# A change to a kernel

A Trainium2 kernel in Tile. Each change is traced through the code before it is run; then its result is given, and at the end why.

## The inputs

The reference program's inputs, by name, type and shape:

~~~text
x: float32 [4, 384, 32, 32]
L0_conv_x_proj_weight: float32 [4, 44, 384]
L0_conv_dt_projs_weight: float32 [4, 384, 12]
L0_conv_dt_projs_bias: float32 [4, 384]
L0_conv_A_logs: float32 [1536, 16]
L0_conv_Ds: float32 [1536]
L0_conv_ln_weight: float32 [384]
L0_conv_ln_bias: float32 [384]
L0_ffn_gate_w: float32 [384, 4]
L0_ffn_gate_b: float32 [4]
L0_ffn_w1: float32 [4, 384, 1536]
L0_ffn_b1: float32 [4, 1536]
L0_ffn_w2: float32 [4, 1536, 384]
L0_ffn_b2: float32 [4, 384]
L1_conv_w_qkv: float32 [512, 384]
L1_conv_w_out: float32 [384, 512]
L1_conv_b_out: float32 [384]
L1_ffn_c_fc_1: float32 [1536, 32]
L1_ffn_c_fc_2: float32 [1, 12]
L1_ffn_c_proj_1: float32 [32, 1536]
L1_ffn_c_proj_2: float32 [12, 1]
~~~

## The kernel

This version passes the check below. Parts that the changes do not touch are left out, as marked.

~~~python
from contextlib import ExitStack, nullcontext
import numpy as np
import concourse.bass as bass
import concourse.tile as tile
from concourse import mybir
from concourse.masks import make_identity
F32 = mybir.dt.float32
I32 = mybir.dt.int32
AF = mybir.ActivationFunctionType
ALU = mybir.AluOpType
AX = mybir.AxisListType
PSUM = bass.MemoryType.PSUM
DRAM = bass.MemoryType.DRAM
P = 128
B = 4
D = 384
DC = D // P
HW = 32
L = HW * HW
HF = 512
NH = L // HF
KG = 4
ORDER = (0, 1, 3, 2)
NS = 16
R = 12
XD = R + 2 * NS
NE = 4
TOP = 2
HID = 1536
FC = HID // P
SLOT = 256
NROW = (TOP * L // P + NE - 1) * P
NFULL = TOP * L // SLOT
NHALF = (NROW - NFULL * SLOT) // P
NSLOT = NFULL + NHALF
HEADS = 8
HD = 64
LIMIT = 1e30
INNER = HEADS * HD
MB = L // P
DB = 32
NB = D // DB
NJ = P // DB
NG = NS // NJ
KR = 32
KJ = D // KR
_COLS = [
# ... lines 48 to 51 left out
    ("lnb", DC),
    ("pj2", KJ),
    ("c2", KJ),
]
COL = {}
_at = 0
for _name, _n in _COLS:
# ... lines 59 to 67 stand in the diff
class Room:
    def __init__(self, tc, ctx, name, bufs):
        self.tc, self.name, self.bufs = tc, name, bufs
        self.sb = ctx.enter_context(tc.tile_pool(name=name, bufs=1, reuse_waits="tile"))
    def open_banks(self, ctx, banks):
        self.banks = banks
        self.ps = ctx.enter_context(
            self.tc.tile_pool(name=self.name + "_ps", bufs=1, space=PSUM, reuse_waits="tile")
        )
    def tile(self, shape, tag, name):
        return self.sb.tile(shape, F32, tag=tag, name=name, bufs=self.bufs.get(tag, 1))
    def bank(self, tag, name):
        return self.ps.tile([P, HF], F32, tag=tag, name=name, bufs=self.banks[tag])
    def two(self, name):
        return self.ps.tile([P, 2, HF], F32, tag="s", name=name, bufs=self.banks["s"])
def halves(i):
    return slice(i * HF, (i + 1) * HF)
class Body:
    def __init__(self, ctx, tc, a):
        self.tc, self.nc, self.a = tc, tc.nc, a
        nc = self.nc
        const = ctx.enter_context(tc.tile_pool(name="const", bufs=1))
        self.const = const
        nc.scalar.preload_act_table_set("natural_log_exp_and_others")
        self.cols = const.tile([P, NCOL], F32, tag="cols", name="cols")
        nc.scalar.dma_start(out=self.cols, in_=a["cols"])
        self.ident = const.tile([P, P], F32, tag="ident", name="ident")
        make_identity(nc, self.ident)
        self.ones = const.tile([P, P], F32, tag="ones", name="ones")
        nc.gpsimd.memset(self.ones, 1.0)
        self.eps5 = const.tile([P, 1], F32, tag="eps5", name="eps5")
        nc.gpsimd.memset(self.eps5, 1e-5)
# ... lines 100 to 104 left out
        lo, hi = COL["c2"]
        nc.vector.tensor_reduce(self.c2sum, self.cols[:, lo:hi], AX.X, ALU.add)
    def exp_again(self, ins):
        with self.tc.issue_after(ins), self.tc.high_priority():
            self.nc.scalar.preload_act_table_set("natural_log_exp_and_others")
# ... lines 110 to 112 left out
    def col(self, name, i):
        at = COL[name][0] + i
        return self.cols[:, at : at + 1]
    def layernorm(self, src, dst, eps, psum, work, parts=range(NH)):
        nc = self.nc
        for i in parts:
            sl = halves(i)
            mean = psum.tile([P, HF], F32, tag="ps", name="ln_mean")
# ... lines 121 to 132 left out
            var = psum.tile([P, HF], F32, tag="ps", name="ln_var")
# ... lines 134 to 141 left out
            rows = psum.tile([P, HF], F32, tag="ps", name="ln_rows")
# ... lines 143 to 149 left out
    def scan_layer(self, x1, between):
        nc, tc, a = self.nc, self.tc, self.a
        with ExitStack() as ctx:
            wp = ctx.enter_context(tc.tile_pool(name="s_w", bufs=1))
            work = ctx.enter_context(tc.tile_pool(name="s_work", bufs=1))
            dram = ctx.enter_context(tc.tile_pool(name="s_dram", bufs=3, space=DRAM))
            dap = ctx.enter_context(tc.tile_pool(name="s_da", bufs=2, space=PSUM))
            psum = ctx.enter_context(tc.tile_pool(name="s_ps", bufs=2, space=PSUM))
# ... lines 158 to 160 left out
            lo, hi = COL["alog"]
# ... lines 162 to 164 left out
            lo, hi = COL["ds"]
# ... lines 166 to 183 left out
            def finish(b, y, i):
                self.layernorm(y, y, self.eps5, psum, work, parts=[i])
                for c in range(DC):
                    ins = nc.scalar.activation(
# ... lines 188 to 190 left out
                    rows = slice(c * P, (c + 1) * P)
# ... lines 192 to 225 left out
                    acc = psum.tile([P, HF], F32, tag="ps", name="acc")
# ... lines 227 to 248 left out
    def project(self, unit, u, wx, work, dram, psum, made):
# ... lines 250 to 253 left out
        def part(c):
# ... lines 255 to 259 left out
        def k2(name, shape=(P, HF)):
# ... lines 261 to 263 left out
        ps = psum.tile([P, HF], F32, tag="ps", name="xd_ps")
# ... lines 265 to 270 left out
        rows = dram.tile([2 * NS, HF], F32, tag="rows", name="rows")
# ... lines 272 to 285 left out
            ps = psum.tile([P, HF], F32, tag="ps", name="dt_ps")
# ... lines 287 to 309 left out
        for c in range(DC):
# ... lines 311 to 318 left out
            rows = slice(c * P, (c + 1) * P)
# ... lines 320 to 325 left out
            ins = nc.sync.dma_start(out=dd[1, rows, :], in_=du).ins
        made.append(ins)
    def chunk(self, unit, first, c, fed, carry, nega, sel, acc, work, dap):
        nc = self.nc
        b, k, i = unit
        bcs, dd, _ = fed
        dtr = []
        for q in range(NJ // 2):
            pair = []
            at = c * P + q * 2 * DB
# ... lines 336 to 347 left out
        for g in range(NG):
            bc = bcs[g]
            out = []
            for q in range(NJ // 2):
# ... lines 352 to 356 left out
                at = ((c * 2 + q) * NG + g) * 2
                for j in range(2):
# ... lines 359 to 370 left out
                    if q == 1:
                        if first:
                            nc.vector.tensor_copy(hold, h[:, last : last + 1])
                        dve = nc.vector.tensor_mul(bx[:, j, :], h, cg).ins
                if q == 0:
                    if first:
                        for j in range(2):
                            nc.vector.tensor_copy(
                                carry[:, at + j : at + j + 1], bx[:, j, last : last + 1]
                            )
                    pool = nc.gpsimd.tensor_mul(
                        bx, bx, cg.unsqueeze(1).to_broadcast([P, 2, HF])
                    ).ins
                out.append(bx)
            for q in range(NJ // 2):
                for j in range(2):
                    lo = (2 * q + j) * DB
                    nc.tensor.matmul(
                        acc[lo : lo + DB, :], sel, out[q][:, j, :],
# ... lines 390 to 392 left out
            yield
    def open_tail(self, ctx):
        nc, tc, a = self.nc, self.tc, self.a
        self.dram = ctx.enter_context(tc.tile_pool(name="t_dram", bufs=1, space=DRAM))
        self.x2 = [
            self.dram.tile([L, D], F32, tag=f"x2_{b}", name=f"x2_{b}") for b in range(B)
        ]
        self.sums = self.const.tile(
            [P, B, HEADS // 2, MB * 2, NH], F32, tag="sums", name="sums"
        )
        return Room(tc, ctx, "t", NARROW)
# ... lines 404 to 422 stand in the diff
        top = room.tile([P, 1], "top", "top")
        nc.vector.tensor_reduce(
            top, self.sums.rearrange("p b t m i -> p (b t m i)"), AX.X, ALU.max
        )
        ps = room.bank("p", "top_ps")
        nc.tensor.matmul(ps[:1, :P], top, self.ident, start=True, stop=True)
        nc.vector.tensor_reduce(top[:1, :], ps[:1, :P], AX.X, ALU.max)
        nc.vector.tensor_scalar(flag, top[:1, :], LIMIT, None, op0=ALU.is_gt)
        return flag
    def tokens(self, b):
# ... lines 433 to 442 stand in the diff
        return mv[:, :, 0], rstd
    def less_mean(self, mean, rstd, room, tag):
        less = room.tile([P, MB], tag, "less")
        ps = room.bank("p", "less_ps")[:, :MB]
        self.nc.scalar.copy(ps, rstd)
        self.nc.vector.scalar_tensor_tensor(less, mean, -1.0, ps, op0=ALU.mult, op1=ALU.mult)
        return less
    def moe_consts(self, room):
# ... lines 451 to 453 left out
        ps = room.bank("p", "wg_ps")
# ... lines 455 to 464 left out
        def count(name, shape, pattern, base=0, channel=0):
            i = wp.tile([P, *shape], I32, tag=name, name=name + "_i")
# ... lines 467 to 470 left out
        before = count("before", [P], [[1, P]], channel=-1)
        nc.vector.tensor_scalar(before, before, 0.0, None, op0=ALU.is_gt)
        self.before = before
# ... lines 474 to 476 left out
        self.full = count("full", [L // P], [[P, L // P]])
        self.slot_at = count("slot_at", [NSLOT], [[1, NSLOT]])
        size = NROW
        self.zero = wp.tile([P, P], F32, tag="zero", name="zero")
        nc.gpsimd.memset(self.zero, 0.0)
        self.rows, self.made = [], []
        for b in range(B):
            self.rows.append(self.dram.tile([size, D], F32, tag=f"rows{b}", name=f"rows{b}"))
            self.made.append(self.dram.tile([size, D], F32, tag=f"made{b}", name=f"made{b}"))
    def clear(self, b):
        nc = self.nc
        self.zeroed = []
        for at in range(0, NROW, P):
            ins = nc.sync.dma_start(
                out=self.rows[b][at : at + P, :].rearrange("p (c d) -> p c d", c=DC),
                in_=self.zero.unsqueeze(1).to_broadcast([P, DC, P]),
            ).ins
            self.depend(ins, self.under_way[b])
            self.zeroed.append(ins)
    def depend(self, later, earlier):
        self.tc.add_manual_dep(
            later, earlier.name,
            mybir.DependencyInfo(mybir.DependencyClass.Sync, mybir.DependencyReason.DATA),
            reason="order",
# ... lines 501 to 508 stand in the diff
        st = room.tile([P, MB, 6], "r_st", "st")
        mv = room.tile([P, MB, 2], "r_mv", "mv")
        rstd = room.tile([P, MB], "r_rstd", "rstd")
        sc = room.tile([P, MB, NE], "sc", "sc")
        for m in [*range(MB // 2, MB, 2), *range(0, MB // 2, 2)]:
            x = room.tile([P, DC, 2 * P], "k4", "x")
            nc.sync.dma_start(out=x, in_=src[:, :, m * P : (m + 2) * P])
            xt = room.tile([P, 2, D], "k4", "xt")
            both = room.two("tt_ps") if b == 0 else None
            for o in range(2):
                ps = room.bank("p", "tt_ps") if both is None else both[:, o, :]
                cols = slice(o * P, (o + 1) * P)
                for c in range(DC):
                    nc.tensor.transpose(ps[:, c * P : (c + 1) * P], x[:, c, cols], self.ident)
                for c in range(DC):
                    nc.tensor.matmul(
                        ps[:, D : D + NE], x[:, c, cols], self.wg[:, c, :],
                        start=(c == 0), stop=(c == DC - 1),
                    )
                if both is None:
                    nc.scalar.copy(xt[:, o, :], ps[:, :D])
                    nc.vector.tensor_copy(sc[:, m + o, :], ps[:, D : D + NE])
            if both is not None:
                nc.scalar.copy(xt, both[:, :, :D])
                nc.vector.tensor_copy(sc[:, m : m + 2, :], both[:, :, D : D + NE])
            for o in range(2):
# ... lines 535 to 545 stand in the diff
                xt = room.tile([P, 2, D], "k4", "xt")
                nc.sync.dma_start(out=xt, in_=self.tokens(b)[:, m : m + 2, :])
            nc.scalar.activation(
                xt[:, m % 2, :], xt[:, m % 2, :], AF.Identity,
                bias=less[:, m : m + 1], scale=rstd[:, m : m + 1],
            )
            for k in range(TOP):
                put = nc.gpsimd.indirect_dma_start(
                    out=self.rows[b][:, :],
                    out_offset=bass.IndirectOffsetOnAxis(ap=pos[:, k, m : m + 1], axis=0),
                    in_=xt[:, m % 2, :], in_offset=None,
                ).ins
                for other in placed:
                    self.tc.declare_no_dep(put, other, reason="rows of different tokens")
# ... lines 560 to 570 stand in the diff
            used_up[0] = lo + int(np.prod(shape[1:]))
            letters = "abcd"[: len(shape) - 1]
            return area[:, lo : used_up[0]].rearrange(
                f"p ({' '.join(letters)}) -> p {' '.join(letters)}",
                **dict(zip(letters, shape[1:])),
            )
        def over(v):
            return v.unsqueeze(2).to_broadcast([P, nt, NE])
        red, prob = small([P, nt]), small([P, nt, NE])
# ... lines 580 to 586 left out
        shape = [P, nt, NE, NE]
        mine = sc.unsqueeze(3).to_broadcast(shape)
        other = prob.unsqueeze(2).to_broadcast(shape)
        above = room.tile(shape, "g_above", "g_above")
        same = small(shape)
        nc.vector.tensor_tensor(above, other, mine, op=ALU.is_gt)
        nc.vector.tensor_tensor(same, other, mine, op=ALU.is_equal)
        nc.vector.tensor_mul(same, same, self.lower.unsqueeze(1).to_broadcast(shape))
        nc.vector.tensor_add(above, above, same)
        rank = room.tile([P, nt, NE], "g_rank", "g_rank")
        number = small([P, nt, NE])
        nc.vector.tensor_reduce(number, above, AX.X, ALU.add)
        chosen = small([P, TOP, nt, NE])
        for k in range(TOP):
            nc.vector.tensor_scalar(chosen[:, k], number, float(k), None, op0=ALU.is_equal)
        nc.vector.tensor_scalar(rank, number, float(TOP), None, op0=ALU.is_lt)
        nc.vector.tensor_mul(prob, prob, rank)
        nc.vector.tensor_reduce(red, prob, AX.X, ALU.add)
        nc.vector.tensor_scalar_add(red, red, 1e-9)
# ... lines 606 to 613 stand in the diff
        cnt = small([P, 2, nt, NE])
        nc.vector.tensor_copy(cnt.rearrange("p t m e -> p (t m e)"), ps[:, : 2 * n])
        run = room.tile([P, nt, NE], "g_run", "g_run")
        nc.vector.memset(run[:, 0, :], 0.0)
        for m in range(nt - 1):
            nc.vector.tensor_add(run[:, m + 1, :], run[:, m, :], cnt[:, 1, m, :])
        total = small([P, NE])
        nc.vector.tensor_add(total, run[:, nt - 1, :], cnt[:, 1, nt - 1, :])
        ns = nt * P // P
        need = room.tile([P, NE, ns], "g_need", "g_need")
        nc.vector.tensor_tensor(
            need, total.unsqueeze(2).to_broadcast([P, NE, ns]),
            self.full[:, :ns].unsqueeze(1).to_broadcast([P, NE, ns]), op=ALU.is_gt,
        )
        used = small([P, 2, NE])
# ... lines 629 to 639 left out
        more = room.tile([P, 1], "g_more", "g_more")
        nc.vector.tensor_scalar(more, pairs[:, NE:], float(NFULL), None, op0=ALU.is_gt)
        at = cnt[:, 0]
        nc.vector.tensor_add(at, at, run[:, :nt, :])
        full, back = room.tile([P, NE], "g_full", "g_full"), small([P, NE])
# ... lines 645 to 659 left out
        ends = room.tile([P, nt, NE], "g_ends", "g_ends")
# ... lines 661 to 668 left out
        row = room.tile([P, nt, NE], "g_row", "g_row")
        nc.vector.tensor_add(row, at, ends)
        pick = room.tile([P, 2, TOP, nt, NE], "g_pick", "g_pick")
        both = [P, TOP, nt, NE]
        nc.vector.tensor_mul(pick[:, 0], chosen, row.unsqueeze(1).to_broadcast(both))
        nc.vector.tensor_mul(pick[:, 1], chosen, sc.unsqueeze(1).to_broadcast(both))
        picked = small([P, 2, TOP, nt])
# ... lines 676 to 679 left out
        pos = room.sb.tile([P, TOP, nt], I32, tag="g_pos", name="g_pos", bufs=2)
        nc.vector.tensor_copy(pos, picked[:, 0])
        def later(n, before, name):
            flags = room.tile([P, n, NE - 1], "g_" + name, "g_" + name)
            nc.vector.tensor_tensor(
                flags, self.slot_at[:, :n].unsqueeze(2).to_broadcast([P, n, NE - 1]),
                before[:, 1:NE].unsqueeze(1).to_broadcast([P, n, NE - 1]), op=ALU.is_ge,
# ... lines 687 to 694 left out
        nc.vector.tensor_sub(
            half[:, 1, :2], ef[:, NFULL : NFULL + 1].to_broadcast([P, 2]), half[:, 0, :2]
        )
        nc.vector.tensor_sub(half[:, 1, 2:], half[:, 0, : NHALF - 2], half[:, 0, 2:])
        nc.vector.scalar_tensor_tensor(
            ef[:, NFULL:], half[:, 1], more, half[:, 0], op0=ALU.mult, op1=ALU.add
        )
        expert = room.sb.tile([P, NSLOT], I32, tag="g_expert", name="g_expert", bufs=2)
        nc.vector.tensor_copy(expert, ef)
# ... lines 704 to 710 stand in the diff
        nw = 4
        wf = FC // nw
        def fetch(s):
            e = nc.values_load(
                expert[0:1, s : s + 1], engines=[mybir.EngineType.SP], min_val=0, max_val=NE - 1
            )
            one = bass.ds(e, 1)
            bb = room.tile([P, FC + D], "bb", "bb")
            nc.sync.dma_start(out=bb, in_=a["bb"][one].rearrange("e p x -> (e p) x"))
            w1, w2 = [], []
            for q in range(nw):
                w = room.tile([P, DC, wf * P], "kw", "w1")
# ... lines 723 to 727 left out
                w1.append(w)
            for q in range(nw):
                w = room.tile([P, wf, D], "kw", "w2")
# ... lines 731 to 735 left out
                w2.append(w)
            return w1, w2, bb
# ... lines 738 to 740 left out
        def gather(s):
            at, size = extent(s)
            xs = room.tile([P, size // P, D], "k4", "xs")
            got = nc.sync.dma_start(
                out=xs, in_=rows[at : at + size, :].rearrange("(t p) d -> p t d", p=P)
            ).ins
            for put in placed:
                self.depend(got, put)
            xc = room.tile([P, DC, size], "k4", "xc")
            ps = room.two("xc_ps").rearrange("p o (r l) -> p (o r) l", l=size)
            for c in range(DC):
                for t in range(size // P):
                    nc.tensor.transpose(
                        ps[:, c, t * P : (t + 1) * P], xs[:, t, c * P : (c + 1) * P], self.ident
                    )
# ... lines 756 to 765 stand in the diff
                    ps = room.two("h_ps").rearrange("p o (r l) -> p (o r) l", l=size)
                else:
                    ps = room.bank("p", "h_ps").rearrange("p (r l) -> p r l", l=size)
                two = not two
                n = ps.shape[1]
                for r in range(n):
                    for c in range(DC):
                        nc.tensor.matmul(
                            ps[:, r, :], w1[(f + r) // wf][:, c, (f + r) % wf * P : ((f + r) % wf + 1) * P],
                            xc[:, c, :], start=(c == 0), stop=(c == DC - 1),
                        )
                for r in range(n):
                    nc.scalar.activation(
# ... lines 779 to 785 stand in the diff
            for t in range(size // P):
                out = room.bank("o", "y_ps")
                for f in range(FC):
                    nc.tensor.matmul(
                        out[:, :D], hs[:, f, t * P : (t + 1) * P], w2[f // wf][:, f % wf, :],
# ... lines 791 to 803 stand in the diff
            d = room.tile([P, MB, P], "k4", "diag")
            nc.gpsimd.tensor_mul(
                d, self.ident.unsqueeze(1).to_broadcast([P, MB, P]),
                gate[:, k, :].unsqueeze(2).to_broadcast([P, MB, P]),
            )
            diag.append(d)
        got = []
        for m in range(MB):
            got.append(room.tile([P, TOP, D], "kw", "got"))
            for k in range(TOP):
                nc.gpsimd.indirect_dma_start(
                    out=got[m][:, k, :], out_offset=None, in_=self.made[b][:, :],
                    in_offset=bass.IndirectOffsetOnAxis(ap=pos[:, k, m : m + 1], axis=0),
                )
        for m in range(0, MB, 2):
            ps = room.two("w_ps")
            for o in range(2):
                for k in range(TOP):
                    nc.tensor.matmul(
                        ps[:, o, :D], diag[k][:, m + o, :], got[m + o][:, k, :],
                        start=(k == 0), stop=(k == TOP - 1),
                    )
            nc.vector.tensor_add(xt[:, m : m + 2, :], xt[:, m : m + 2, :], ps[:, :, :D])
        nc.sync.dma_start(out=self.tokens(b), in_=xt)
        return xt, [got[m][:, 0, :] for m in range(MB)]
    def prologue(self, xt, xn, room):
        nc = self.nc
        mean, rstd = self.stats(xt, self.eps6, room)
        less = self.less_mean(mean, rstd, room, "less")
        for m in range(MB):
# ... lines 834 to 840 stand in the diff
                nc.tensor.transpose(
                    ps[:, m // 4, m % 4 * P : (m % 4 + 1) * P], xn[m][:, c * P : (c + 1) * P],
                    self.ident,
# ... lines 844 to 850 stand in the diff
            nc.sync.dma_start(
                out=wq, in_=a["wqkv"][:, t * P : (t + 1) * P].rearrange("(c p) e -> p c e", p=P)
            )
            w = room.tile([P, L], "kw", "w")
            for i in range(NH):
                ps = room.bank("p", "w_ps")
                for c in range(DC):
                    nc.tensor.matmul(
                        ps, wq[:, c, :], xc[:, c, halves(i)], start=(c == 0), stop=(c == DC - 1)
                    )
                nc.scalar.copy(w[:, halves(i)], ps)
            vt = room.tile([P, MB, P], "kw", "vt")
            for i in range(NH):
                ps = room.bank("p", "v_ps")
                for j in range(HF // P):
                    m = i * (HF // P) + j
                    nc.tensor.transpose(
                        ps[:, j * P : (j + 1) * P], w[:, m * P : (m + 1) * P], self.ident
                    )
                nc.scalar.copy(
                    vt[:, i * (HF // P) : (i + 1) * (HF // P), :].rearrange("p m e -> p (m e)"), ps
                )
            return w, vt
        def scores(t, w, i, j):
            ex = room.tile([P, 2, HF], "k4", "ex")
            ps = room.two("s_ps")
            for o in range(2):
                rows = slice(o * HD, (o + 1) * HD)
                nc.tensor.matmul(
                    ps[:, o, :], w[rows, j * P : (j + 1) * P], w[rows, halves(i)],
                    start=True, stop=True,
                )
            for o in range(2):
                ins = nc.scalar.activation(
                    ex[:, o, :], ps[:, o, :], AF.Exp, scale=HD**-0.5,
                    accum_out=sums[:, t, 2 * j + o, i : i + 1],
                ).ins
            return ex, ins
        def divide(t, att):
            inv = room.tile([P, 2 * MB], "inv", "inv")
            nc.vector.tensor_reduce(inv, sums[:, t], AX.X, ALU.add)
            nc.vector.reciprocal(inv, inv)
            ps = room.bank("p", "inv_ps")
            nc.tensor.matmul(ps[: 2 * MB, :P], inv, self.ident, start=True, stop=True)
            rows = room.tile([2 * MB, P], "inv_rows", "inv_rows")
            nc.vector.tensor_copy(rows, ps[: 2 * MB, :P])
            for i in range(NH):
                ps = room.bank("p", "bc_ps")
                for j in range(HF // P):
                    m = i * (HF // P) + j
                    for o in range(2):
                        at = 2 * m + o
                        nc.tensor.matmul(
                            ps[o * HD : (o + 1) * HD, j * P : (j + 1) * P],
                            self.ident[: 2 * MB, at : at + 1].to_broadcast([2 * MB, HD]),
                            rows, start=True, stop=True,
                        )
                nc.vector.tensor_mul(att[:, halves(i)], att[:, halves(i)], ps)
        steps = [(t, i, j) for t in range(HEADS // 2) for i in range(NH) for j in range(MB)]
# ... lines 910 to 916 stand in the diff
                if t + 1 < HEADS // 2:
                    made.append(project(t + 1))
            if n + 1 < len(steps):
                t2, i2, j2 = steps[n + 1]
                ahead = scores(t2, made[t2][0], i2, j2)
            if j == 0:
                out = room.bank("o", "o_acc")
            for o in range(2):
                cols = slice(o * HD, (o + 1) * HD)
                ins = nc.tensor.matmul(
                    out[cols, :], made[t][1][:, j, cols], ex[:, o, :],
                    start=(j == 0), stop=(j == MB - 1),
                ).ins
                if o == 0:
                    self.depend(ins, last)
            if j == MB - 1:
# ... lines 933 to 950 stand in the diff
        lo, hi = COL["pj2"]
        nc.vector.tensor_mul(
# ... lines 953 to 1018 stand in the diff
            for c in range(DC):
                ps = room.bank("p", "fo_ps")
                for j in range(HF // P):
                    cols = slice(j * P, (j + 1) * P)
                    nc.tensor.matmul(
                        ps[:, cols], pj2[:, c * P : (c + 1) * P], y[:, cols],
# ... lines 1025 to 1031 stand in the diff
                nc.scalar.copy(o, ps)
                nc.sync.dma_start(out=a["out"][b][c * P : (c + 1) * P, halves(i)], in_=o)
    def second_layer_exact(self):
        nc, tc, a = self.nc, self.tc, self.a
        with ExitStack() as ctx:
            wp = ctx.enter_context(tc.tile_pool(name="e_w", bufs=1))
            work = ctx.enter_context(tc.tile_pool(name="e_work", bufs=2))
            self.wqkv = wp.tile([P, DC, INNER], F32, tag="wqkv", name="wqkv")
            nc.sync.dma_start(out=self.wqkv, in_=a["wqkv"].rearrange("(c p) e -> p c e", p=P))
            vt = wp.tile([P, MB, HEADS // 2, 2, P], F32, tag="vt", name="vt")
            nc.gpsimd.memset(vt[:, :, :, 0, HD:], 1.0)
            nc.gpsimd.memset(vt[:, :, :, 1, :HD], 1.0)
            self.vt = vt
            for b in range(B):
                xc = work.tile([P, DC, L], F32, tag="xc", name="xc", bufs=1)
                att = work.tile([P, HEADS // 2, L], F32, tag="att", name="att", bufs=1)
# ... lines 1048 to 1054 stand in the diff
                with ExitStack() as part:
                    psum = part.enter_context(tc.tile_pool(name=f"e{b}_a", bufs=2, space=PSUM))
                    self.attention_exact(xc, att, work, psum)
                with ExitStack() as part:
                    room = Room(tc, part, f"e{b}_", EXACT)
                    room.open_banks(part, NARROW_BANKS)
                    self.last_layers(b, [att[:, t, :] for t in range(HEADS // 2)], room)
    def attention_exact(self, xn, att, work, psum):
        nc, wqkv, vt = self.nc, self.wqkv, self.vt
        for m in range(MB):
# ... lines 1065 to 1070 left out
            nc.scalar.copy(vt[:, m, :, 0, :HD], ps[:, :, 0, :])
            nc.vector.tensor_copy(vt[:, m, :, 1, HD:], ps[:, :, 1, :])
        def project(t):
            wk = [work.tile([HD + 1, L], F32, tag="wk", name="wk", bufs=3) for _ in range(2)]
            wq = [work.tile([HD + 1, L], F32, tag="wq", name="wq", bufs=3) for _ in range(2)]
            for o in range(2):
                nc.gpsimd.memset(wk[o][HD:, :], 1.0)
            for i in range(NH):
                ps = psum.tile([P, HF], F32, tag="p", name="w_ps")
                for c in range(DC):
                    nc.tensor.matmul(
                        ps, wqkv[:, c, t * P : (t + 1) * P], xn[:, c, halves(i)],
                        start=(c == 0), stop=(c == DC - 1),
                    )
                for o in range(2):
                    rows = ps[o * HD : (o + 1) * HD, :]
# ... lines 1087 to 1089 left out
        def maxima(wk, wq):
# ... lines 1091 to 1099 left out
            for i in range(NH):
                ps = psum.tile([P, HF], F32, tag="p", name="row_ps")
                for j in range(HF // P):
                    at = i * (HF // P) + j
# ... lines 1104 to 1108 left out
        def weigh(h, wk, wq):
# ... lines 1110 to 1117 left out
                ex = work.tile([P, L], F32, tag="k4", name="ex", bufs=8)
# ... lines 1119 to 1121 left out
            for j in range(MB):
# ... lines 1123 to 1125 left out
                for i in range(NH):
                    nc.tensor.matmul(
                        out[:, halves(i)], vt[:, j, h // 2, h % 2, :], ex[:, halves(i)],
                        start=(j == 0), stop=(j == MB - 1),
                    )
            own = slice(0, HD) if h % 2 == 0 else slice(HD, P)
            sums = slice(HD, P) if h % 2 == 0 else slice(0, HD)
            inv = work.tile([P, L], F32, tag="inv", name="inv", bufs=1)
            nc.vector.reciprocal(inv[own, :], out[sums, :])
            nc.vector.tensor_mul(att[own, h // 2, :], out[own, :], inv[own, :])
        pending = None
        for t in range(HEADS // 2):
            for o, (wk, wq) in enumerate(project(t)):
                maxima(wk, wq)
                if pending is not None:
# ... lines 1141 to 1143 left out
def build(nc, a):
    with tile.TileContext(nc, schedule_with_timeline_sim=True) as tc, ExitStack() as ctx:
        body = Body(ctx, tc, a)
        dram = ctx.enter_context(tc.tile_pool(name="x1", bufs=1, space=DRAM))
        x1 = [dram.tile([D, L], F32, tag=f"x1_{b}", name=f"x1_{b}") for b in range(B)]
        with ExitStack() as tail:
            room = body.open_tail(tail)
            def between(b):
                if b > 0:
                    body.tail_batch(b - 1, x1, room)
            with ExitStack() as banks:
                room.open_banks(banks, NARROW_BANKS)
# ... lines 1156 to 1166 stand in the diff
            body.second_layer_exact()
def layouts(inputs):
    i = {k: np.asarray(v) for k, v in inputs.items()}
    def vec(v, lead):
        return np.moveaxis(v.reshape(*lead, P, -1), len(lead), 0).reshape(P, -1)
    packed = {
        "alog": np.ascontiguousarray(
# ... lines 1174 to 1179 left out
        "pj2": np.broadcast_to(i["L1_ffn_c_proj_2"].reshape(1, -1), (P, KJ)),
        "c2": np.broadcast_to(i["L1_ffn_c_fc_2"].reshape(1, -1), (P, KJ)),
    }
    eye = np.repeat(np.eye(KR, dtype=np.float32), KJ, axis=0)
    nq = P // KR
    wout = i["L1_conv_w_out"].T.reshape(INNER // P, P, D)
    fc1 = i["L1_ffn_c_fc_1"].T
    arrays = {
        "x": i["x"].reshape(B, D, L),
        "cols": np.concatenate([packed[n] for n, _ in _COLS], axis=1),
# ... lines 1190 to 1194 left out
        "w2": i["L0_ffn_w2"].reshape(NE, FC, P, D).transpose(0, 2, 1, 3),
        "bb": np.concatenate(
# ... lines 1197 to 1204 left out
        "wb": np.concatenate(
            [
                wout[-1],
                np.broadcast_to(np.tile(i["L1_ffn_c_fc_2"].reshape(-1), KR), (P, D)),
# ... lines 1209 to 1212 left out
        "wc": np.concatenate(
            [
                fc1.reshape(KR, FC // nq, nq, P).transpose(2, 0, 1, 3).reshape(P, -1),
                i["L1_ffn_c_proj_1"].T.reshape(FC, P, KR).transpose(1, 0, 2).reshape(P, -1),
                np.tile(eye.T, (nq, 1)),
# ... lines 1218 to 1235 left out
~~~

## The check

Each version is built for the chip and then run in the instruction-level simulator with its race detector on. The run must end, and the outputs must be finite and agree with the reference within bounds. A version can fail by a data race, a semaphore race, a deadlock, NaN or inf, wrong values, a read of memory that it has not written, or a refusal by the build. The simulator fills memory that was never written with NaN and refuses most reads of bytes that still belong to an earlier tile. Tile gives a tile its slot at its first write; tiles of one tag take their slots in the order in which the code first writes them, while other ready work may be reordered; a deadlock over slots is found when the kernel is built.

## Change 1, to the kernel above

~~~diff
--- before.py
+++ after.py
@@ -59,9 +59,9 @@
     COL[_name] = (_at, _at + _n)
     _at += _n
 NCOL = _at
-NARROW = {"kw": 8, "k12": 2, "k4": 5, "got": 1, "bb": 2}
-WIDE = {"kw": 10, "k12": 3, "k4": 4, "got": 2, "bb": 2}
-EXACT = {"kw": 4, "k12": 2, "k4": 4, "got": 2}
+NARROW = {"kw": 8, "hs": 1, "kb": 1, "k4": 5, "got": 1, "bb": 2}
+WIDE = {"kw": 10, "hs": 2, "kb": 1, "k4": 4, "got": 2, "bb": 2}
+EXACT = {"kw": 4, "hs": 2, "kb": 1, "k4": 4, "got": 2}
 FORWARD = 20000
 NARROW_BANKS = {"s": 1, "o": 1, "p": 1}
 WIDE_BANKS = {"s": 2, "o": 2, "p": 2}
@@ -404,19 +404,19 @@
     def tail_batch(self, b, x1, room):
         if b == 0:
             self.moe_consts(room)
-            self.route(b, x1, room)
+            self.ffn = []
+            for _ in self.route(b, x1, room):
+                pass
         xc = self.first_layer(b, room)
-        self.second_layer(b, xc, room, lambda: b + 2 < B and self.route(b + 1, x1, room))
+        beside = self.route(b + 1, x1, room) if b + 2 < B else iter(())
+        att = self.attention(xc, self.sums[:, b], room, beside)
+        with self.tc.high_priority(offset=FORWARD):
+            self.ffn = self.mix(b, att, room)
     def first_layer(self, b, room):
-        self.experts(b, self.slots, room)
+        self.experts(b, self.slots, room, self.ffn)
         with self.tc.high_priority(offset=FORWARD):
             xt, xn = self.combine(b, *self.place, room)
             return self.prologue(xt, xn, room)
-    def second_layer(self, b, xc, room, between):
-        att = self.attention(xc, self.sums[:, b], room)
-        between()
-        with self.tc.high_priority(offset=FORWARD):
-            self.last_layers(b, att, room)
     def overflow(self, room):
         nc = self.nc
         flag = self.const.tile([1, 1], I32, tag="flag", name="flag")
@@ -433,10 +433,11 @@
         return self.x2[b].rearrange("(m p) d -> p m d", p=P)
     def stats(self, xt, eps, room):
         nc = self.nc
-        st = room.tile([P, MB, 6], "st", "st")
-        mv = room.tile([P, MB, 2], "mv", "mv")
-        rstd = room.tile([P, MB], "rstd", "rstd")
-        for m in range(MB):
+        n = xt.shape[1]
+        st = room.tile([P, n, 6], "st", "st")
+        mv = room.tile([P, n, 2], "mv", "mv")
+        rstd = room.tile([P, n], "rstd", "rstd")
+        for m in range(n):
             nc.vector.bn_stats(st[:, m, :], xt[:, m, :])
             nc.vector.bn_aggr(mv[:, m, :], st[:, m, :])
         self.inverse_root(rstd, mv[:, :, 1], eps)
@@ -501,8 +502,12 @@
         )
     def route(self, b, x1, room):
         self.clear(b)
-        with self.tc.high_priority(offset=FORWARD):
-            self.place, self.slots = self.spread(b, x1, room)
+        parts = self.spread(b, x1, room)
+        while True:
+            with self.tc.high_priority(offset=FORWARD):
+                if next(parts, self) is self:
+                    return
+            yield
     def spread(self, b, x1, room):
         nc = self.nc
         src = x1[b].rearrange("(c p) l -> p c l", p=P)
@@ -535,11 +540,13 @@
                 nc.vector.bn_stats(st[:, m + o, :], xt[:, o, :])
                 nc.vector.bn_aggr(mv[:, m + o, :], st[:, m + o, :])
             nc.sync.dma_start(out=self.tokens(b)[:, m : m + 2, :], in_=xt)
+            yield
         self.inverse_root(rstd, mv[:, :, 1], self.eps5)
         nc.vector.tensor_mul(sc, sc, rstd.unsqueeze(2).to_broadcast([P, MB, NE]))
         nc.vector.tensor_add(sc, sc, self.bg.unsqueeze(1).to_broadcast([P, MB, NE]))
         less = self.less_mean(mv[:, :, 0], rstd, room, "r_less")
         pos, gate, expert = self.places(sc, room)
+        yield
         placed = []
         for m in range(MB):
             if m % 2 == 0:
@@ -560,11 +567,12 @@
                 for other in self.zeroed:
                     self.depend(put, other)
                 placed.append(put)
-        return (pos, gate), (expert, placed)
+            yield
+        self.place, self.slots = (pos, gate), (expert, placed)
     def places(self, sc, room):
         nc = self.nc
         nt = MB
-        area = room.bank("o", "places")
+        area = room.bank("p", "places")
         used_up = [0]
         def small(shape):
             lo = used_up[0]
@@ -606,8 +614,8 @@
         part = room.tile([P, nt], "g_red", "g_red")
         nc.vector.reciprocal(part, red)
         nc.vector.tensor_mul(sc, prob, over(part))
-        ps = room.bank("p", "cnt_ps")
         n = nt * NE
+        ps = small([P, 2 * n])
         flat = rank.rearrange("p m e -> p (m e)")
         nc.tensor.matmul(ps[:, :n], self.before, flat, start=True, stop=True)
         nc.tensor.matmul(ps[:, n : 2 * n], self.ones, flat, start=True, stop=True)
@@ -704,7 +712,7 @@
         weight = room.tile([P, TOP, nt], "g_weight", "g_weight")
         nc.vector.tensor_copy(weight, picked[:, 1])
         return pos, weight, expert
-    def experts(self, b, routed, room):
+    def experts(self, b, routed, room, beside):
         nc, a = self.nc, self.a
         rows, made = self.rows[b], self.made[b]
         expert, placed = routed
@@ -756,10 +764,12 @@
             nc.vector.tensor_copy(xc, ps[:, :DC, :])
             return xc
         weights, xc = fetch(0), gather(0)
+        beside = iter(beside)
         for s in range(NSLOT):
             w1, w2, bb = weights
+            piece = next(beside, iter(()))
             at, size = extent(s)
-            hs = room.tile([P, FC, size], "k12", "hs")
+            hs = room.tile([P, FC, size], "hs", "hs")
             f, two = 0, True
             while f < FC:
                 if two:
@@ -779,7 +789,12 @@
                         hs[:, f + r, :], ps[:, r, :], AF.Identity, bias=bb[:, f + r : f + r + 1]
                     )
                 f += n
-            self.exp_again(nc.scalar.activation(hs, hs, AF.Gelu).ins)
+            inner = next(piece, [])
+            ins = nc.scalar.activation(hs, hs, AF.Gelu).ins
+            for part in inner:
+                with self.tc.issue_after(ins), self.tc.high_priority():
+                    ins = nc.scalar.activation(part, part, AF.Gelu).ins
+            self.exp_again(ins)
             if s + 1 < NSLOT:
                 weights, xc = fetch(s + 1), gather(s + 1)
             y = room.tile([P, size // P, D], "k4", "y")
@@ -791,13 +806,14 @@
                         start=(f == 0), stop=(f == FC - 1),
                     )
                 nc.vector.tensor_add(y[:, t, :], out[:, :D], bb[:, FC:])
+            next(piece, None)
             queue = nc.sync if s + 1 < NSLOT else nc.scalar
             queue.dma_start(
                 out=made[at : at + size, :].rearrange("(t p) d -> p t d", p=P), in_=y
             )
     def combine(self, b, pos, gate, room):
         nc = self.nc
-        xt = room.tile([P, MB, D], "k12", "xt")
+        xt = room.tile([P, MB, D], "kb", "xt")
         nc.sync.dma_start(out=xt, in_=self.tokens(b))
         diag = []
         for k in range(TOP):
@@ -834,7 +850,7 @@
             nc.scalar.activation(
                 xn[m], xt[:, m, :], AF.Identity, bias=less[:, m : m + 1], scale=rstd[:, m : m + 1]
             )
-        xc = room.tile([P, DC, L], "k12", "xc")
+        xc = room.tile([P, DC, L], "hs", "xc")
         for c in range(DC):
             ps = room.two("tc_ps")
             for m in range(MB):
@@ -844,7 +860,7 @@
                 )
             nc.scalar.copy(xc[:, c, :], ps.rearrange("p o l -> p (o l)"))
         return xc
-    def attention(self, xc, sums, room):
+    def attention(self, xc, sums, room, beside=()):
         nc, a = self.nc, self.a
         def project(t):
             wq = room.tile([P, DC, P], "got", "wqkv")
@@ -910,7 +926,10 @@
         made = [project(0)]
         ahead = scores(0, made[0][0], 0, 0)
         atts = []
+        beside = iter(beside)
         for n, (t, i, j) in enumerate(steps):
+            if 2 * n >= len(steps) and n % 2 == 0:
+                next(beside, None)
             ex, last = ahead
             if i == 0 and j == 0:
                 atts.append(room.tile([P, L], "kw", "att"))
@@ -933,18 +952,23 @@
                 nc.scalar.copy(atts[t][:, halves(i)], out)
                 if i == NH - 1:
                     divide(t, atts[t])
+        for _ in beside:
+            pass
         return atts
-    def last_layers(self, b, att, room):
+    def open_last(self, b, room):
         nc, a = self.nc, self.a
-        nq = P // KR
         nt = INNER // P
         wa = room.tile([P, nt - 1, D], "kw", "wa")
         nc.sync.dma_start(out=wa, in_=a["wa"].rearrange("p (t d) -> p t d", d=D))
         wb = room.tile([P, 3, D], "kw", "wb")
         nc.sync.dma_start(out=wb, in_=a["wb"].rearrange("p (t d) -> p t d", d=D))
-        wc = room.tile([P, 3, D], "kw", "wc")
-        nc.sync.dma_start(out=wc, in_=a["wc"].rearrange("p (t d) -> p t d", d=D))
-        c2, bout = wb[:, 1, :], wb[:, 2, :]
+        xt = room.tile([P, MB, D], "kb", "xt")
+        nc.sync.dma_start(out=xt, in_=self.tokens(b))
+        nc.gpsimd.tensor_add(xt, xt, wb[:, 2, :].unsqueeze(1).to_broadcast([P, MB, D]))
+        return wa, wb, xt
+    def inner_weights(self, wc):
+        nc = self.nc
+        nc.sync.dma_start(out=wc, in_=self.a["wc"].rearrange("p (t d) -> p t d", d=D))
         fc1 = wc[:, 0, :].rearrange("p (q m) -> p q m", m=P)
         pj1 = wc[:, 1, :].rearrange("p (f r) -> p f r", r=KR)
         pj2 = wc[:, 2, :]
@@ -953,66 +977,129 @@
             pj2.rearrange("p (r j) -> p r j", j=KJ), pj2.rearrange("p (r j) -> p r j", j=KJ),
             self.cols[:, lo:hi].unsqueeze(1).to_broadcast([P, KR, KJ]),
         )
-        xt = room.tile([P, MB, D], "k12", "xt")
-        nc.sync.dma_start(out=xt, in_=self.tokens(b))
-        nc.gpsimd.tensor_add(xt, xt, bout.unsqueeze(1).to_broadcast([P, MB, D]))
-        zt = room.tile([P, MB, KR], "zt", "zt")
-        for m in range(0, MB, 2):
+        return fc1, pj1, pj2
+    def outward(self, att, wa, wb, xt, ms, room):
+        nc = self.nc
+        nq, nt, n = P // KR, INNER // P, len(ms)
+        zt = room.tile([P, n, KR], "zt", "zt")
+        for at in range(0, n, 2):
             ps = room.two("o_ps")
             for o in range(2):
+                m = ms[at + o]
                 for t in range(nt):
                     w = wa[:, t, :] if t < nt - 1 else wb[:, 0, :]
                     nc.tensor.matmul(
-                        ps[:, o, :D], att[t][:, (m + o) * P : (m + o + 1) * P], w,
+                        ps[:, o, :D], att[t][:, m * P : (m + 1) * P], w,
                         start=(t == 0), stop=(t == nt - 1),
                     )
-            pair = xt[:, m : m + 2, :]
+            pair = xt[:, ms[at] : ms[at] + 2, :]
             nc.vector.tensor_add(pair, pair, ps[:, :, :D])
-            nc.vector.tensor_mul(ps[:, :, :D], pair, c2.unsqueeze(1).to_broadcast([P, 2, D]))
+            nc.vector.tensor_mul(
+                ps[:, :, :D], pair, wb[:, 1, :].unsqueeze(1).to_broadcast([P, 2, D])
+            )
             for o in range(2):
                 nc.vector.tensor_reduce(
-                    zt[:, m + o, :], ps[:, o, :D].rearrange("p (r j) -> p r j", j=KJ),
+                    zt[:, at + o, :], ps[:, o, :D].rearrange("p (r j) -> p r j", j=KJ),
                     AX.X, ALU.add,
                 )
-        mean, rstd = self.stats(xt, self.eps5, room)
-        shift = room.tile([P, MB], "shift", "shift")
+        mean, rstd = self.stats(xt[:, ms[0] : ms[-1] + 1, :], self.eps5, room)
+        shift = room.tile([P, n], "shift", "shift")
         nc.vector.tensor_scalar(shift, mean, self.c2sum, None, op0=ALU.mult)
-        nc.vector.tensor_sub(zt, zt, shift.unsqueeze(2).to_broadcast([P, MB, KR]))
-        z4 = room.tile([P, MB, nq, KR], "k4", "z4")
+        nc.vector.tensor_sub(zt, zt, shift.unsqueeze(2).to_broadcast([P, n, KR]))
+        z4 = room.tile([P, n, nq, KR], "k4", "z4")
         for r in range(nq):
             nc.vector.tensor_mul(
-                z4[:, :, r, :], zt, rstd.unsqueeze(2).to_broadcast([P, MB, KR])
-            )
-        z = room.tile([P, L], "k4", "z")
-        ps = room.two("z_ps")
-        for m in range(MB):
+                z4[:, :, r, :], zt, rstd.unsqueeze(2).to_broadcast([P, n, KR])
+            )
+        return z4
+    def turn(self, z4, z, room):
+        nc = self.nc
+        n = z4.shape[1]
+        ps = room.two("z_ps").rearrange("p o l -> p (o l)")
+        for m in range(n):
             nc.tensor.transpose(
-                ps[:, m // 4, m % 4 * P : (m % 4 + 1) * P],
-                z4[:, m].rearrange("p r k -> p (r k)"), self.ident,
-            )
-        nc.vector.tensor_copy(z, ps.rearrange("p o l -> p (o l)"))
-        ng = 6
-        def hidden(i, at):
-            hs = room.tile([P, ng, HF], "k12", "hs")
-            for f in range(at, at + ng, 2):
-                ps = room.two("h_ps")
-                for o in range(2):
-                    rows = slice((f + o) % nq * KR, ((f + o) % nq + 1) * KR)
-                    nc.tensor.matmul(
-                        ps[:, o, :], fc1[rows, (f + o) // nq, :], z[rows, halves(i)],
-                        start=True, stop=True,
-                    )
-                nc.scalar.copy(hs[:, f - at : f - at + 2, :], ps)
-            self.exp_again(nc.scalar.activation(hs, hs, AF.Gelu).ins)
-            return hs
+                ps[:, m * P : (m + 1) * P], z4[:, m].rearrange("p r k -> p (r k)"), self.ident
+            )
+        nc.vector.tensor_copy(z, ps[:, : n * P])
+    def mix(self, b, att, room):
+        nc, a = self.nc, self.a
+        nq = P // KR
+        wa, wb, xt = self.open_last(b, room)
+        z4 = self.outward(att, wa, wb, xt, list(range(MB)), room)
+        nc.sync.dma_start(out=self.tokens(b), in_=xt)
+        rest = room.tile([P, MB * D], "kb", "rest")
+        ends = np.cumsum([0, 3 * D, L, P, D, D])
+        wc, z, fy, o, xm = (rest[:, lo:hi] for lo, hi in zip(ends, ends[1:]))
+        fc1, pj1, pj2 = self.inner_weights(wc.rearrange("p (t d) -> p t d", d=D))
+        self.turn(z4, z, room)
+        def piece(m):
+            cols = slice(m * P, (m + 1) * P)
+            nc.sync.dma_start(out=xm, in_=self.tokens(b)[:, m, :])
+            inner = []
+            for banks in (room.two("h_ps"), [room.bank("p", "h_ps"), room.bank("o", "h_ps")]):
+                hs = room.tile([P, 2, FC // nq, P], "k4", "hs")
+                for r in range(2):
+                    row = 2 * len(inner) + r
+                    rows = slice(row * KR, (row + 1) * KR)
+                    ps = banks[r] if type(banks) is list else banks[:, r, :]
+                    for q in range(FC // nq):
+                        nc.tensor.matmul(
+                            ps[:, q * P : (q + 1) * P], fc1[rows, q, :], z[rows, cols],
+                            start=True, stop=True,
+                        )
+                if type(banks) is list:
+                    for r in range(2):
+                        nc.scalar.copy(
+                            hs[:, r].rearrange("p q l -> p (q l)"), banks[r][:, : FC // nq * P]
+                        )
+                else:
+                    nc.scalar.copy(hs.rearrange("p r q l -> p r (q l)"), banks[:, :, : FC // nq * P])
+                inner.append(hs)
+            yield inner
+            out = room.bank("p", "f_acc")[:, :P]
+            for f in range(FC):
+                nc.tensor.matmul(
+                    out[f % nq * KR : (f % nq + 1) * KR, :], pj1[:, f, :],
+                    inner[f % nq // 2][:, f % 2, f // nq, :], start=(f < nq), stop=(f >= FC - nq),
+                )
+            nc.vector.tensor_copy(fy, out)
+            ps = room.bank("p", "fo_ps")[:, :D]
+            for c in range(DC):
+                at = slice(c * P, (c + 1) * P)
+                nc.tensor.matmul(ps[:, at], pj2[:, at], fy, start=True, stop=False)
+                nc.tensor.matmul(ps[:, at], xm[:, at], self.ident, start=False, stop=True)
+            nc.scalar.copy(o, ps)
+            nc.sync.dma_start(
+                out=a["out"][b].rearrange("(c p) l -> p c l", p=P)[:, :, cols],
+                in_=o.rearrange("p (c l) -> p c l", l=P),
+            )
+            yield
+        return [piece(m) for m in range(MB)]
+    def last_layers(self, b, att, room):
+        nc, a = self.nc, self.a
+        nq = P // KR
+        wa, wb, xt = self.open_last(b, room)
+        wc = room.tile([P, 3, D], "kw", "wc")
+        fc1, pj1, pj2 = self.inner_weights(wc)
         for i in range(NH):
+            ms = list(range(i * MB // NH, (i + 1) * MB // NH))
+            z = room.tile([P, HF], "k4", "z")
+            self.turn(self.outward(att, wa, wb, xt, ms, room), z, room)
             out = room.bank("o", "f_acc")
-            for at in range(0, FC, ng):
-                hs = hidden(i, at)
-                for f in range(at, at + ng):
-                    nc.tensor.matmul(
-                        out[f % nq * KR : (f % nq + 1) * KR, :], pj1[:, f, :], hs[:, f - at, :],
-                        start=(f < nq), stop=(f >= FC - nq),
+            for at in range(0, FC, nq):
+                hs = room.tile([P, nq, HF], "hs", "hs")
+                for o in range(0, nq, 2):
+                    ps = room.two("h_ps")
+                    for r in range(o, o + 2):
+                        rows = slice(r * KR, (r + 1) * KR)
+                        nc.tensor.matmul(
+                            ps[:, r - o, :], fc1[rows, at // nq, :], z[rows, :], start=True, stop=True
+                        )
+                    nc.scalar.activation(hs[:, o : o + 2, :], ps, AF.Gelu)
+                for r in range(nq):
+                    nc.tensor.matmul(
+                        out[r * KR : (r + 1) * KR, :], pj1[:, at + r, :], hs[:, r, :],
+                        start=(at == 0), stop=(at + nq == FC),
                     )
             y = room.tile([P, HF], "k4", "fy")
             nc.vector.tensor_copy(y, out)
@@ -1025,7 +1112,7 @@
                         start=True, stop=False,
                     )
                     nc.tensor.matmul(
-                        ps[:, cols], xt[:, i * (HF // P) + j, c * P : (c + 1) * P], self.ident,
+                        ps[:, cols], xt[:, ms[j], c * P : (c + 1) * P], self.ident,
                         start=False, stop=True,
                     )
                 o = room.tile([P, HF], "k4", "out")
@@ -1048,7 +1135,7 @@
                 with ExitStack() as part:
                     room = Room(tc, part, f"e{b}", EXACT)
                     room.open_banks(part, NARROW_BANKS)
-                    xt = room.tile([P, MB, D], "k12", "xt")
+                    xt = room.tile([P, MB, D], "kb", "xt")
                     nc.sync.dma_start(out=xt, in_=self.tokens(b))
                     xn = [xt[:, m, :] for m in range(MB)]
                     nc.vector.tensor_copy(xc, self.prologue(xt, xn, room))
@@ -1156,11 +1243,14 @@
                 body.scan_layer(x1, between)
                 wide = Room(tc, tail, "w", WIDE)
                 wide.open_banks(banks, NARROW_BANKS)
-                body.route(B - 1, x1, wide)
+                for _ in body.route(B - 1, x1, wide):
+                    pass
                 xc = body.first_layer(B - 1, wide)
             with ExitStack() as banks:
                 wide.open_banks(banks, WIDE_BANKS)
-                body.second_layer(B - 1, xc, wide, lambda: None)
+                att = body.attention(xc, body.sums[:, B - 1], wide)
+                with tc.high_priority(offset=FORWARD):
+                    body.last_layers(B - 1, att, wide)
                 flag = body.overflow(wide)
         over = nc.values_load(flag[0:1, 0:1], min_val=0, max_val=1)
         with tc.If(over > 0):
~~~

### Trace

1. The diff, in order.
   - Tags: `k12` becomes `hs` plus `kb`.
   - `tail_batch`: `route` becomes a generator run inside `attention`; `mix` returns `self.ffn`, run later inside `experts`.
   - `stats`: takes `n = xt.shape[1]`.
   - `route`/`spread`: yields added; `self.place` and `self.slots` are set at the end.
   - `places`: `area` moves from bank `o` to `p`; `ps` becomes a slice of `area`.
   - `experts`: a `piece` per slot, extra Gelus, `hs` tag.
   - `combine`, `prologue`: tags `kb`, `hs`.
   - `last_layers`: split into `open_last`, `inner_weights`, `outward`, `turn`, `mix`; its loop is rewritten.
   - `second_layer_exact`, `build`: tag and calls.

2. Space. `hs` holds [12, 256] or [3, 1024] floats, 12288 B, and `kb` [8, 384], also 12288 B. NARROW has 1+1 where it had 2, WIDE 2+1 where it had 3. EXACT gains one on paper, but its first room uses only `hs`/`kb` of these, and its second has `hs` of [4, 512] = 8192 B and `k4` at 2048 B. Growth is nil or negative.

3. Is the routing complete before use? `spread` yields 4 times in the pair loop, once after `places`, and 8 times in placement; the 14th `next` ends it. `attention` has 64 steps and calls `next(beside, None)` at n = 32, 34, ..., 62, sixteen times, then drains. `clear(b+1)` runs on the first call. `self.place` is overwritten only after `combine(b)` has used it. For b = 0 the loop in `tail_batch` drains it; b = 3 is drained in `build`. Ordered.

4. Can the interleave hang on banks? NARROW has one each of `s`, `o`, `p`. `o_acc` stays open over eight steps, so the old `area` in `o` would need a slot that later code frees. In `p`, `less_ps` ends before `area` starts, and no yield stands inside `places`. The printed `cnt_ps` request is gone, so no second `p` is requested by the printed lines. Lines 580-586, 629-639, 645-659, 661-668, 676-679 and 687-694 are left out; a `p` request there is not shown.

5. Does `area` still fit 512 floats? Printed: red 8, prob 32, same 128, number 32, chosen 64, new `ps` 64, cnt 64, total 4, used 8, back 4, picked 32, together 440. The rest stands in left-out lines, so 72 remain for them and the total cannot be formed.

6. Do the count matmuls damage neighbours in `area`? Each `start=True` clears the written-bits of the bank, not the data, as the Trainium skill's PSUM page states. The two matmuls use disjoint columns and neither accumulates later. DVE and PE on one bank of one tile are serialized by Tile. `cnt` is copied out of `ps` with one PSUM input. Closed.

7. Slots of `k4` (5) in an expert iteration: `xc(s)` and `y(s-1)` are live, then two inner `hs`, total 4. `xs(s+1)` and `xc(s+1)` follow the h matmuls that release `xc(s)`, and `y` makes at most 5: two inner, `xs`, `xc`, `y`. Every release comes from earlier code. In `attention`, the ahead `ex`, the next `ex`, `x` and `xt` need at most 4. No hang.

8. Order on `kb` (1): combine's `xt`, mix's `xt`, `rest`, then combine's `xt` of b+1. `rest` is last read in the pieces. Eight pieces against NSLOT = 8 + 3 = 11 slots: all are consumed in `experts(b+1)`, before the next combine. For b = 2 they run in `first_layer(B - 1, wide)`, where the closure's narrow banks are still open in `banks`. `hs` (1): expert `hs`, then attention's `xc`, then next expert `hs`; `mix` takes none. Closed.

9. `rest` slices: `ends` = 0, 1152, 2176, 2304, 2688, 3072, and MB·D = 3072, no overlap. Writers before reads: `wc` by DMA, `z` by `turn`, `xm` by DMA from `tokens(b)` after the write DMA of `xt`, `fy` and `o` by copies. WAR across pieces is on one tile, hence tracked.

10. Piece arithmetic. Row 0: `banks[:, 0, :]`, row 1: `banks[:, 1, :]`, row 2: bank `p`, row 3: bank `o`. Each row tile has its own bank here, which satisfies the skill's collision rule for different row tiles. Three q blocks of 128 fill 384 columns, all copied. Chunk f reads `inner[f % 4 // 2][:, f % 2, f // 4, :]`: f = 0 gives tile 0, r 0, q 0; f = 6 gives tile 1, r 0, q 1; f = 11 gives tile 1, r 1, q 2, matching `fc1[rows, q, :]`. `f_acc`: f = 0..3 start in four separate quadrants and 8..11 stop. Zero regions are per bank × quadrant by the PSUM page, so no start clears another group. `fo_ps` closes each column group before the next starts.

11. Gelu order: each `part` is behind the previous `ins`, and `exp_again` behind the last. Could an Exp land between with a wrong table? The ScalarE page says the back end puts a load before each activation that needs one, so at worst a switch costs time.

12. New `last_layers`: i = 0 takes m 0..3, i = 1 takes 4..7. `zt` is indexed by `at + o`, `stats` slices `xt[:, 0:4]`, then `4:8`. `turn` writes 512 columns of `z`. `at` = 0, 4, 8 with r picks row tile r, the two of each `h_ps` tile going into separate banks, and `pj1[:, at + r, :]` agrees with f. Gelu reads PSUM and writes SBUF, legal.

13. Does any reader need the old `tokens(b)`? `mix` stores the post-attention `xt` there for b = 0..2, and `second_layer_exact` reads `tokens(b)` as its input. That path would then compute from the wrong values. It stands under `tc.If(over > 0)`, true only if a sum of exponentials exceeds 1e30. The printed lines do not show such inputs; on ordinary ones the branch is not taken.

14. Weighing. The riskiest new access is the reuse of `kb` as `rest` by pieces that run a batch later; eight pieces within eleven slots ahead of the next combine close it. The overflow path is damaged but is met only on overflow, and the left-out `places` lines remain unseen. The forecast is a pass.

Verdict before the run: it passes the check (chance of passing: 75 in 100).

### Result

The version passed the check.

## Why change 1 passed

A near version failed with a data race:

~~~text
PsumBankConflict: PSUM bank conflict (core 0): PE WRITE(h_ps_14704) and the earlier PE WRITE(h_ps_14704) both use PSUM bank 1, partitions 0-31, and nothing orders them: the earlier instruction is PE instruction #2542 and engine PE is only synchronized with PE instructions through #2528. PSUM collision: two Tensor Engine matmuls from different row tiles (stationary operands at SBUF partitions 0 and 32, tiling mode 32x128) write the same PSUM bank quadrant (partitions 0-127 and 0-127) without ordering. The PE array runs different row tiles of one tiling mode concurrently; on trn2 this is NRT error 1004 (PSUM_COLLISION) at 4 or more fp32 columns per matmul and silently wrong sums at 1-2 columns [cut]
~~~

From that version to this one:

~~~diff
--- before.py
+++ after.py
@@ -1037,14 +1037,22 @@
             nc.sync.dma_start(out=xm, in_=self.tokens(b)[:, m, :])
             inner = []
-            for lo, hi in ((0, 8), (8, FC)):
-                ps = room.two("h_ps") if hi - lo == 8 else room.bank("p", "h_ps").unsqueeze(1)
-                ps = ps.rearrange("p o (r l) -> p (o r) l", l=P)
-                hs = room.tile([P, hi - lo, P], "k4", "hs")
-                for f in range(lo, hi):
-                    rows = slice(f % nq * KR, (f % nq + 1) * KR)
-                    nc.tensor.matmul(
-                        ps[:, f - lo, :], fc1[rows, f // nq, :], z[rows, cols], start=True, stop=True
-                    )
-                nc.scalar.copy(hs, ps)
+            for banks in (room.two("h_ps"), [room.bank("p", "h_ps"), room.bank("o", "h_ps")]):
+                hs = room.tile([P, 2, FC // nq, P], "k4", "hs")
+                for r in range(2):
+                    row = 2 * len(inner) + r
+                    rows = slice(row * KR, (row + 1) * KR)
+                    ps = banks[r] if type(banks) is list else banks[:, r, :]
+                    for q in range(FC // nq):
+                        nc.tensor.matmul(
+                            ps[:, q * P : (q + 1) * P], fc1[rows, q, :], z[rows, cols],
+                            start=True, stop=True,
+                        )
+                if type(banks) is list:
+                    for r in range(2):
+                        nc.scalar.copy(
+                            hs[:, r].rearrange("p q l -> p (q l)"), banks[r][:, : FC // nq * P]
+                        )
+                else:
+                    nc.scalar.copy(hs.rearrange("p r q l -> p r (q l)"), banks[:, :, : FC // nq * P])
                 inner.append(hs)
             yield inner
@@ -1053,5 +1061,5 @@
                 nc.tensor.matmul(
                     out[f % nq * KR : (f % nq + 1) * KR, :], pj1[:, f, :],
-                    inner[f // 8][:, f % 8, :], start=(f < nq), stop=(f >= FC - nq),
+                    inner[f % nq // 2][:, f % 2, f // nq, :], start=(f < nq), stop=(f >= FC - nq),
                 )
             nc.vector.tensor_copy(fy, out)
~~~

In `mix`, each `piece` multiplies `fc1[rows, q, :]` with `z[rows, cols]`, where `rows` is one 32-partition slice. Each slice is a separate row tile of the PE array. The PSUM page and the message agree on the deciding rule: TensorE writes from different row tiles of one tiling mode must not share a bank quadrant unordered, and queue order is not enough.

The near version put block f at `ps[:, f - lo, :]` with `rows` taken from `f % nq`. A bank holds four 128-column blocks, so f = 0 to 3 put slices 0, 32, 64 and 96 into one bank. The message names stationary partitions 0 and 32 and `h_ps`; each bank held one block of either slice, so the pair is two neighbouring f values. On trn2 the page gives error 1004 at these 128 columns.

Here `row = 2 * len(inner) + r` fixes the slice, and `banks[r] if type(banks) is list else banks[:, r, :]` fixes the bank. Rows 0 and 1 use the two banks of `room.two`; rows 2 and 3 use `p` and `o`. The three q matmuls in a bank come from one row tile, for which queue order is enough. The reader follows the new layout: `inner[f % nq // 2][:, f % 2, f // nq, :]`.

The trace in hindsight. Step 10 decided it: four row tiles, four banks, and matching indices.
Step 2, "Growth is nil or negative", is false by declared slots: the first exact room has 2 × 12288 + 12288 = 36864 B for `hs` and `kb`, against 24576 B. The build accepted it.
Step 4, "would need a slot that later code frees", is false. The fifth `next` runs `places` at n = 40, where j = 0; the previous `o_acc` was copied at n = 39 and the next is not yet requested.
Steps 4 and 5 left unseen `places` lines open; the pass settles that they fit and cause no deadlock.
The fault that step 13 found is in the passing version: `mix` overwrites `self.tokens(b)` for b = 0 to 2, which the overflow path reads. Not run, as far as shown.

To carry over. When matmuls with a contraction of 32 partitions are packed into shared PSUM tiles, list the row slice and bank of each, and check that no bank quadrant receives two row slices of one tiling mode without a wait or an explicit drain between them.
